# Edge-sum phase of the graph convolution: batched loading of window indices on the vector engine, and building the side sort's one-hot columns half a turn ahead

A Trainium2 kernel in raw Bass, reviewed for correctness before it was run.

## The reference

~~~python
import numpy as np
import jax
import jax.numpy as jnp
def _softmax(x, axis=-1):
    return jax.nn.softmax(x, axis=axis)
def _gelu(x):
    return jax.nn.gelu(x, approximate=True)
def _silu(x):
    return jax.nn.silu(x)
def _sigmoid(x):
    return jax.nn.sigmoid(x)
def _layernorm(x, axis=-1, eps=1e-05):
    m = jnp.mean(x, axis=axis, keepdims=True)
    v = jnp.var(x, axis=axis, keepdims=True)
    return (x - m) / jnp.sqrt(v + eps)
def _scatter_add(tgt, idx, src, axis=0):
    return tgt.at[idx].add(src)
def _segment_sum(src, seg, n):
    return jax.ops.segment_sum(src, seg, n)
kernel_name = 'mk_gnn_ffn_d2_gnn_r32_d3ac1d'
def setup_inputs(seed: int=0):
    np.random.seed(seed)
    _w = jnp.asarray
    def _rec_inputs():
        import jax
        import jax.numpy as jnp
        _gk = jax.random.key(seed)
        x = -0.0003713 + 1 * jax.random.normal(jax.random.fold_in(_gk, 1), (3125, 256), jnp.float32)
        src = jax.random.randint(jax.random.fold_in(_gk, 2), (50000,), 0, 3125, jnp.int32)
        dst = jnp.minimum((3125 * jax.random.uniform(jax.random.fold_in(_gk, 3), (50000,)) ** 2.0).astype(jnp.int32), 99999)
        _o = jnp.argsort(dst, stable=True)
        src = src[_o]
        dst = dst[_o]
        return (x, src, dst)
    x, src, dst = _rec_inputs()
    def _L0_gnn_setup():
        import jax, jax.numpy as jnp
        import numpy as np
        N_NODES = 50000
        N_EDGES = 25000
        IN_FEATS = 256
        N_HIDDEN = 256
        def _degree_norms(src, dst, n_nodes):
            ones = jnp.ones(src.shape, jnp.float32)
            out_deg = jax.ops.segment_sum(ones, src, num_segments=n_nodes)
            in_deg = jax.ops.segment_sum(ones, dst, num_segments=n_nodes)
            norm_src = jax.lax.rsqrt(jnp.maximum(out_deg, 1.0))
            norm_dst = jax.lax.rsqrt(jnp.maximum(in_deg, 1.0))
            return (norm_src, norm_dst)
        def _graph_conv(h, W, b, src, dst, norm_src, norm_dst, activation):
            h = h * norm_src[:, None] @ W
            msg = h[src]
            agg = jax.ops.segment_sum(msg, dst, num_segments=h.shape[0])
            out = agg * norm_dst[:, None] + b
            if activation:
                out = jax.nn.relu(out)
            return out
        key = jax.random.key(seed)
        ks = jax.random.split(key, 8)
        scale_in = 1.0 / np.sqrt(IN_FEATS)
        scale_h = 1.0 / np.sqrt(N_HIDDEN)
        return {'features': jax.random.normal(ks[0], (N_NODES, IN_FEATS), jnp.float32), 'W0': jax.random.normal(ks[1], (IN_FEATS, N_HIDDEN), jnp.float32) * scale_in, 'b0': jnp.zeros((N_HIDDEN,), jnp.float32), 'W1': jax.random.normal(ks[2], (N_HIDDEN, N_HIDDEN), jnp.float32) * scale_h, 'b1': jnp.zeros((N_HIDDEN,), jnp.float32), 'W2': jax.random.normal(ks[3], (N_HIDDEN, N_HIDDEN), jnp.float32) * scale_h, 'b2': jnp.zeros((N_HIDDEN,), jnp.float32), 'src': jax.random.randint(ks[4], (N_EDGES,), 0, N_NODES, jnp.int32), 'dst': jax.random.randint(ks[5], (N_EDGES,), 0, N_NODES, jnp.int32)}
    _L0_gnn_all = _L0_gnn_setup()
    _L0_gnn_in = {k: v for k, v in _L0_gnn_all.items() if k in ('W0', 'b0', 'W1', 'b1', 'W2', 'b2')}
    del _L0_gnn_all
    def _L0_ffn_setup():
        import jax, jax.numpy as jnp
        import numpy as np
        B, S, H, F, E, K = (8, 128, 256, 512, 16, 2)
        EPS = 1e-05
        key = jax.random.key(seed)
        ks = jax.random.split(key, 9)
        sc = 0.02
        return {'x': jax.random.normal(ks[0], (B, S, H), dtype=jnp.float32), 'gate_w': jax.random.normal(ks[1], (H, E), dtype=jnp.float32) * sc, 'gate_b': jnp.zeros((E,), dtype=jnp.float32), 'w1': jax.random.normal(ks[2], (E, H, F), dtype=jnp.float32) * sc, 'b1': jnp.zeros((E, F), dtype=jnp.float32), 'w2': jax.random.normal(ks[3], (E, F, H), dtype=jnp.float32) * sc, 'b2': jnp.zeros((E, H), dtype=jnp.float32), 'gamma': jnp.ones((H,), dtype=jnp.float32), 'beta': jnp.zeros((H,), dtype=jnp.float32)}
    _L0_ffn_all = _L0_ffn_setup()
    _L0_ffn_in = {k: v for k, v in _L0_ffn_all.items() if k in ('gate_w', 'gate_b', 'w1', 'b1', 'w2', 'b2', 'gamma', 'beta')}
    del _L0_ffn_all
    def _L1_gnn_setup():
        import jax, jax.numpy as jnp
        import numpy as np
        N_NODES = 50000
        N_EDGES = 50000
        IN_DIM, OUT_DIM, N_HEADS = (256, 64, 4)
        EPS = 1e-12
        key = jax.random.key(seed)
        k1, k2, k3, k4, k5 = jax.random.split(key, 5)
        h = jax.random.normal(k1, (N_NODES, IN_DIM), dtype=jnp.float32)
        edge_index = jax.random.randint(k2, (2, N_EDGES), 0, N_NODES, dtype=jnp.int32)
        W = jax.random.normal(k3, (IN_DIM, OUT_DIM), dtype=jnp.float32) * 0.05
        Wl = jax.random.normal(k4, (N_HEADS, OUT_DIM), dtype=jnp.float32) * 0.05
        Wr = jax.random.normal(k5, (N_HEADS, OUT_DIM), dtype=jnp.float32) * 0.05
        b = jnp.zeros((OUT_DIM,), dtype=jnp.float32)
        return {'h': h, 'W': W, 'Wl': Wl, 'Wr': Wr, 'b': b, 'edge_index': edge_index}
    _L1_gnn_all = _L1_gnn_setup()
    _L1_gnn_in = {k: v for k, v in _L1_gnn_all.items() if k in ('W', 'Wl', 'Wr', 'b')}
    del _L1_gnn_all
    def _L1_ffn_setup():
        import jax, jax.numpy as jnp
        import numpy as np
        B, T, D, H, E = (16, 128, 256, 512, 8)
        key = jax.random.key(seed)
        ks = jax.random.split(key, 5)
        x = jax.random.normal(ks[0], (B, T, D), dtype=jnp.float32)
        gate_w = jax.random.normal(ks[1], (D, E), dtype=jnp.float32) * 0.02
        gate_b = jnp.zeros((E,), dtype=jnp.float32)
        W1 = jax.random.normal(ks[2], (E, D, H), dtype=jnp.float32) * 0.02
        b1 = jnp.zeros((E, H), dtype=jnp.float32)
        W2 = jax.random.normal(ks[3], (E, H, D), dtype=jnp.float32) * 0.02
        b2 = jnp.zeros((E, D), dtype=jnp.float32)
        return {'x': x, 'gate_w': gate_w, 'gate_b': gate_b, 'W1': W1, 'b1': b1, 'W2': W2, 'b2': b2}
    _L1_ffn_all = _L1_ffn_setup()
    _L1_ffn_in = {k: v for k, v in _L1_ffn_all.items() if k in ('gate_w', 'gate_b', 'W1', 'b1', 'W2', 'b2')}
    del _L1_ffn_all
    return {'x': x, 'src': src, 'dst': dst, 'L0_gnn_W0': _L0_gnn_in['W0'], 'L0_gnn_b0': _L0_gnn_in['b0'], 'L0_gnn_W1': _L0_gnn_in['W1'], 'L0_gnn_b1': _L0_gnn_in['b1'], 'L0_gnn_W2': _L0_gnn_in['W2'], 'L0_gnn_b2': _L0_gnn_in['b2'], 'L0_ffn_gate_w': _L0_ffn_in['gate_w'], 'L0_ffn_gate_b': _L0_ffn_in['gate_b'], 'L0_ffn_w1': _L0_ffn_in['w1'], 'L0_ffn_b1': _L0_ffn_in['b1'], 'L0_ffn_w2': _L0_ffn_in['w2'], 'L0_ffn_b2': _L0_ffn_in['b2'], 'L0_ffn_gamma': _L0_ffn_in['gamma'], 'L0_ffn_beta': _L0_ffn_in['beta'], 'L1_gnn_W': _L1_gnn_in['W'], 'L1_gnn_Wl': _L1_gnn_in['Wl'], 'L1_gnn_Wr': _L1_gnn_in['Wr'], 'L1_gnn_b': _L1_gnn_in['b'], 'L1_ffn_gate_w': _L1_ffn_in['gate_w'], 'L1_ffn_gate_b': _L1_ffn_in['gate_b'], 'L1_ffn_W1': _L1_ffn_in['W1'], 'L1_ffn_b1': _L1_ffn_in['b1'], 'L1_ffn_W2': _L1_ffn_in['W2'], 'L1_ffn_b2': _L1_ffn_in['b2']}
def reference(x, src, dst, L0_gnn_W0, L0_gnn_b0, L0_gnn_W1, L0_gnn_b1, L0_gnn_W2, L0_gnn_b2, L0_ffn_gate_w, L0_ffn_gate_b, L0_ffn_w1, L0_ffn_b1, L0_ffn_w2, L0_ffn_b2, L0_ffn_gamma, L0_ffn_beta, L1_gnn_W, L1_gnn_Wl, L1_gnn_Wr, L1_gnn_b, L1_ffn_gate_w, L1_ffn_gate_b, L1_ffn_W1, L1_ffn_b1, L1_ffn_W2, L1_ffn_b2):
    import jax
    import jax.numpy as jnp
    def _L0_gnn_ref(features, W0, b0, W1, b1, W2, b2, src, dst):
        import jax, jax.numpy as jnp
        import numpy as np
        N_NODES = 50000
        N_EDGES = 25000
        IN_FEATS = 256
        N_HIDDEN = 256
        def _degree_norms(src, dst, n_nodes):
            ones = jnp.ones(src.shape, jnp.float32)
            out_deg = jax.ops.segment_sum(ones, src, num_segments=n_nodes)
            in_deg = jax.ops.segment_sum(ones, dst, num_segments=n_nodes)
            norm_src = jax.lax.rsqrt(jnp.maximum(out_deg, 1.0))
            norm_dst = jax.lax.rsqrt(jnp.maximum(in_deg, 1.0))
            return (norm_src, norm_dst)
        def _graph_conv(h, W, b, src, dst, norm_src, norm_dst, activation):
            h = h * norm_src[:, None] @ W
            msg = h[src]
            agg = jax.ops.segment_sum(msg, dst, num_segments=h.shape[0])
            out = agg * norm_dst[:, None] + b
            if activation:
                out = jax.nn.relu(out)
            return out
        n = features.shape[0]
        norm_src, norm_dst = _degree_norms(src, dst, n)
        h = _graph_conv(features, W0, b0, src, dst, norm_src, norm_dst, True)
        h = _graph_conv(h, W1, b1, src, dst, norm_src, norm_dst, True)
        h = _graph_conv(h, W2, b2, src, dst, norm_src, norm_dst, False)
        return h
    def _L0_ffn_ref(x, gate_w, gate_b, w1, b1, w2, b2, gamma, beta):
        import jax, jax.numpy as jnp
        import numpy as np
        B, S, H, F, E, K = (8, 128, 256, 512, 16, 2)
        EPS = 1e-05
        gate_logits = x @ gate_w + gate_b
        topk_vals, topk_idx = jax.lax.top_k(gate_logits, K)
        topk_w = jax.nn.softmax(topk_vals, axis=-1)
        h = jax.nn.relu(jnp.einsum('bsh,ehf->bsef', x, w1) + b1)
        expert_out = jnp.einsum('bsef,efh->bseh', h, w2) + b2
        sel = jnp.take_along_axis(expert_out, topk_idx[:, :, :, None], axis=2)
        moe = jnp.sum(topk_w[..., None] * sel, axis=2)
        y = x + moe
        mu = jnp.mean(y, axis=-1, keepdims=True)
        var = jnp.var(y, axis=-1, keepdims=True)
        return (y - mu) / jnp.sqrt(var + EPS) * gamma + beta
    def _L1_gnn_ref(h, W, Wl, Wr, b, edge_index):
        import jax, jax.numpy as jnp
        import numpy as np
        N_NODES = 50000
        N_EDGES = 50000
        IN_DIM, OUT_DIM, N_HEADS = (256, 64, 4)
        EPS = 1e-12
        N = h.shape[0]
        H = Wl.shape[0]
        x = h @ W
        el = x @ Wl.T
        er = x @ Wr.T
        src, dst = (edge_index[0], edge_index[1])
        e = el[src] + er[dst]
        e = jnp.exp(jax.nn.leaky_relu(e, negative_slope=0.2))
        rowsum = jax.ops.segment_sum(e, src, num_segments=N)
        w = e / jnp.maximum(rowsum, EPS)[src]
        heads = [jax.ops.segment_sum(w[:, hd:hd + 1] * x[dst], src, num_segments=N) for hd in range(H)]
        out = jnp.stack(heads, axis=1)
        out = jax.nn.elu(out + b)
        return out.reshape(N, H * x.shape[1])
    def _L1_ffn_ref(x, gate_w, gate_b, W1, b1, W2, b2):
        import jax, jax.numpy as jnp
        import numpy as np
        B, T, D, H, E = (16, 128, 256, 512, 8)
        Bb, Tt, Dd = x.shape
        Ee = gate_w.shape[1]
        xf = x.reshape(-1, Dd)
        N = xf.shape[0]
        logits = xf @ gate_w + gate_b
        probs = jax.nn.softmax(logits, axis=-1)
        top2_vals, top2_idx = jax.lax.top_k(probs, 2)
        cw = jnp.zeros((N, Ee), dtype=xf.dtype).at[jnp.arange(N)[:, None], top2_idx].add(top2_vals)
        def step(acc, params):
            w1, bb1, w2, bb2, we = params
            h = jax.nn.gelu(xf @ w1 + bb1, approximate=False)
            y = h @ w2 + bb2
            return (acc + we[:, None] * y, None)
        out, _ = jax.lax.scan(step, jnp.zeros_like(xf), (W1, b1, W2, b2, cw.T))
        return out.reshape(Bb, Tt, Dd)
    edge_index = jnp.stack([src, dst])
    x = x + _L0_gnn_ref(_layernorm(x, axis=-1), L0_gnn_W0, L0_gnn_b0, L0_gnn_W1, L0_gnn_b1, L0_gnn_W2, L0_gnn_b2, src, dst)
    x = x + _L0_ffn_ref(_layernorm(x, axis=-1)[None], L0_ffn_gate_w, L0_ffn_gate_b, L0_ffn_w1, L0_ffn_b1, L0_ffn_w2, L0_ffn_b2, L0_ffn_gamma, L0_ffn_beta)[0]
    x = x + _L1_gnn_ref(_layernorm(x, axis=-1), L1_gnn_W, L1_gnn_Wl, L1_gnn_Wr, L1_gnn_b, edge_index)
    x = x + _L1_ffn_ref(_layernorm(x, axis=-1)[None], L1_ffn_gate_w, L1_ffn_gate_b, L1_ffn_W1, L1_ffn_b1, L1_ffn_W2, L1_ffn_b2)[0]
    return x
_drawn_inputs = setup_inputs
def setup_inputs(seed=0):
    import zlib
    import numpy as np
    out = dict(_drawn_inputs(seed))
    spreads = {'L0_gnn_b0': (0.0, 0.1),
     'L0_gnn_b1': (0.0, 0.1),
     'L0_gnn_b2': (0.0, 0.1),
     'L0_ffn_gate_b': (0.0, 0.1),
     'L0_ffn_b1': (0.0, 0.7),
     'L0_ffn_b2': (0.0, 0.1),
     'L0_ffn_gamma': (1.0, 0.2),
     'L0_ffn_beta': (0.0, 0.1),
     'L1_gnn_b': (0.0, 0.1),
     'L1_ffn_gate_b': (0.0, 0.8),
     'L1_ffn_b1': (0.0, 0.8),
     'L1_ffn_b2': (0.0, 0.647)}
    factors = {'L0_gnn_W0': 5.729,
     'L1_gnn_Wl': 7.346,
     'L1_ffn_gate_w': 4.067,
     'L1_ffn_W1': 5.893,
     'L1_ffn_W2': 5.5}
    for name, (base, spread) in spreads.items():
        noise = np.random.default_rng([zlib.crc32(name.encode()), seed]).standard_normal(out[name].shape)
        drawn = base * np.exp(spread * noise) if base else spread * noise
        out[name] = jnp.asarray(drawn.astype(out[name].dtype))
    for name, factor in factors.items():
        out[name] = (out[name] * factor).astype(out[name].dtype)
    return out
~~~

## The kernel before

This version passed the check below.

Parts that the change does not touch are left out, as marked.

~~~python
from contextlib import ExitStack
import concourse.bass as bass
from concourse import mybir
F32 = mybir.dt.float32
F16 = mybir.dt.float16
I32 = mybir.dt.int32
U32 = mybir.dt.uint32
ALU = mybir.AluOpType
ACT = mybir.ActivationFunctionType
AX = mybir.AxisListType
P = 128
D = 256
NODES = 3125
TILES = -(-NODES // P)
LAST = NODES - (TILES - 1) * P
EDGES = 50000
EP = 125
EM = EDGES // EP
EC = (EDGES + TILES * (P - 1)) // P + 1
EC = -(-EC // 16) * 16
FF = 512
E0, E1 = 16, 8
HEADS, HD = 4, 64
PM = 2 * TILES
RING = 5
EPS_LN = 1e-5
ROWSUM_EPS = 1e-12
GW = HD + 2 * HEADS
# ... lines 29 to 33 left out
class Chain:
    def __init__(self, eng, sem):
        self.eng, self.sem, self.n, self.term = eng, sem, 0, None
    def __call__(self, ins):
        self.n += 1
        ins.then_inc(self.sem, 1)
        self.eng.wait_ge(self.sem, self.n if self.term is None else self.term + self.n)
    def loop(self, count, per):
        start = self.n
        with self.eng.Fori(0, count) as i:
# ... lines 44 to 54 left out
def allocate(nc, ctx):
# ... lines 56 to 58 left out
    def sb(name, shape, dt=F32):
        return ctx.enter_context(nc.sbuf_tensor(name, shape, dt))
# ... lines 61 to 82 left out
    k.ps = ctx.enter_context(nc.psum_tensor("ps", [P, 8, 512], F32))
    return k
def phase(k, name):
    ctx = ExitStack()
    def sem(n):
        k.spent.append(k.nc.alloc_semaphore(f"{name}_{n}"))
        return k.spent[-1]
    sb = lambda n, s, d=F32: ctx.enter_context(k.nc.sbuf_tensor(f"{name}_{n}", s, d))
# ... lines 91 to 95 left out
def setup(k, x, src, dst, edge_src, edge_dst):
    nc = k.nc
    ctx, sem, sb = phase(k, "setup")
    with ctx:
# ... lines 100 to 117 left out
        def _(pool):
# ... lines 119 to 126 left out
            link(pool.iota(k.iota1[:], pattern=[[1, P]], base=1, channel_multiplier=0,
                           allow_small_or_imprecise_dtypes=True))
            link(pool.iota(k.iota_f[:], pattern=[[1, EC]], base=0, channel_multiplier=0,
                           allow_small_or_imprecise_dtypes=True))
            link(pool.iota(k.iota_h[:], pattern=[[1, EC]], base=0, channel_multiplier=0,
                           allow_small_or_imprecise_dtypes=True))
class Sort:
    def __init__(self, k, ctx, name, np_, m, buckets, c, key, node, slot, local, owner, pos=None, valid=None,
                 room=None, width=None):
        self.k, self.name, self.np_, self.m, self.buckets, self.c = k, name, np_, m, buckets, c
        self.key, self.node, self.slot, self.local, self.owner, self.pos, self.valid = key, node, slot, local, owner, pos, valid
        width = m if width is None else width
        self.width = width
        def sb(n, shape, dt=F32):
            return ctx.enter_context(k.nc.sbuf_tensor(f"{name}_{n}", shape, dt))
        def wide(n, dt=F32):
            if room is None:
                return sb(n, [P, width], dt)[0:np_, :]
            wide.at += width
            part = room[0:np_, wide.at - width:wide.at]
            return part if dt == F32 else part.bitcast(dt)
        wide.at = 0
        self.bucket, self.local1, self.part_a, self.part_b, self.chunk, self.lane = (
            wide(n) for n in ("bucket", "local1", "part_a", "part_b", "chunk", "lane"))
        self.mask, self.count, self.acc, self.zero = (wide(n) for n in ("mask", "count", "acc", "zero"))
        self.int_a, self.int_b = wide("int_a", I32), wide("int_b", I32)
        self.cnt, self.pad, self.inc, self.base = (sb(n, [P, 32]) for n in ("cnt", "pad", "inc", "base"))
# ... lines 154 to 156 left out
        self.slot_a, self.slot_b = ps[:, 6, 0:c], ps[:, 7, 0:c]
        self.pre, self.tot, self.tot_t = ps[0:np_, 3, 0:buckets], ps[0:np_, 3, 64:64 + buckets], ps[0:buckets, 3, 128:129]
        self.ends_ps, self.owner_ps = ps[0:buckets, 4, 0:1], ps[0:1, 5, 0:c]
        self.past = sb("past", [32, c])
# ... lines 161 to 163 left out
    def dve_keys(self, dve, link):
        k, m, buckets, c = self.k, self.m, self.buckets, self.c
        cut = slice(0, m)
        bucket, local1 = self.bucket[:, cut], self.local1[:, cut]
        int_a, int_b = self.int_a[:, cut], self.int_b[:, cut]
        if self.width > m:
            rest = slice(m, self.width)
            link(dve.memset(self.chunk[:, rest], -1.0))
            for a in (self.lane, self.part_a, self.part_b):
# ... lines 173 to 187 left out
        for b in link.loop(buckets, 1):
            link(dve.tensor_scalar(self.mask[:, cut], bucket, k.iota_f[0:self.np_, bass.ds(b, 1)], 0.0,
                                   ALU.is_equal, ALU.add, accum_out=self.cnt[0:self.np_, bass.ds(b, 1)]))
        dve.sem_inc(self.counted, 1)
        q = slice(0, self.np_)
        dve.wait_ge(self.totals, 1)
        link(dve.tensor_scalar(self.pad_i[q, 0:buckets], self.tot, 127.0, None, ALU.add))
# ... lines 195 to 200 left out
        link(dve.scalar_tensor_tensor(self.base[q, 0:buckets], self.pre, -1.0, self.base[q, 0:buckets], ALU.add, ALU.add))
        n = slice(0, buckets)
        link(dve.tensor_scalar(self.tot_i[n, :], self.tot_t, 127.0, None, ALU.add))
        link(dve.tensor_scalar(self.tot_i[n, :], self.tot_i[n, :], 7, None, ALU.logical_shift_right))
# ... lines 205 to 211 left out
    def pe_keys(self, pe):
        k, buckets = self.k, self.buckets
        pe.wait_ge(self.counted, 1)
        cnt, np_ = self.cnt[0:self.np_, 0:buckets], self.np_
        pe.matmul(self.pre, k.before[0:np_, 0:np_], cnt, start=True, stop=True)
        pe.matmul(self.tot, k.ones[0:np_, 0:np_], cnt, start=True, stop=True)
        pe.matmul(self.tot_t, cnt, k.ones[0:np_, 0:1], start=True, stop=True).then_inc(self.totals, 1)
        pe.wait_ge(self.tot_ready, 1)
        pe.matmul(self.ends_ps, k.upto[0:buckets, 0:buckets], self.tot_f[0:buckets, :], start=True,
# ... lines 221 to 224 left out
    RANK_LINKS = 3
    def dve_rank(self, dve, link, b):
        cut, q = slice(0, self.m), slice(0, self.np_)
        mask, count = self.mask[:, cut], self.count[:, cut]
        link(dve.tensor_scalar(mask, self.bucket[:, cut], self.k.iota_f[q, bass.ds(b, 1)], None, ALU.is_equal))
        link(dve.tensor_tensor_scan(count, mask, self.zero[:, cut], self.base[q, bass.ds(b, 1)], ALU.add, ALU.add))
        dve.sem_inc(self.scanned, 1)
        link(dve.copy_predicated(self.acc[:, cut], mask.bitcast(I32), count))
    def dve_places(self, dve, link):
        cut = slice(0, self.m)
        where = self.int_a[:, cut] if self.pos is None else self.pos
        link(dve.tensor_copy(where, self.acc[:, cut]))
        link(dve.tensor_scalar(self.int_b[:, cut], where, 7, None, ALU.logical_shift_right))
        link(dve.tensor_copy(self.chunk[:, cut], self.int_b[:, cut]))
        link(dve.tensor_scalar(self.int_b[:, cut], where, 127, None, ALU.bitwise_and))
        link(dve.tensor_copy(self.lane[:, cut], self.int_b[:, cut]))
        if self.valid is not None:
            link(dve.scalar_tensor_tensor(self.chunk[:, cut], self.chunk[:, cut], 1.0, self.valid, ALU.add, ALU.mult))
            link(dve.tensor_scalar(self.chunk[:, cut], self.chunk[:, cut], -1.0, None, ALU.add))
    def dve_slots(self, dve, link):
        low = self.k.slot_low[:, 0:self.c]
        link(dve.tensor_copy(self.slot, self.slot_b))
        link(dve.tensor_scalar(low, self.slot, 255, None, ALU.bitwise_and))
        link(dve.tensor_copy(self.local, low))
        link(dve.tensor_scalar(self.slot, self.slot, 8, None, ALU.logical_shift_right))
        link(dve.scalar_tensor_tensor(self.slot, self.slot_a, 4.0, self.slot, ALU.mult, ALU.add))
class Columns:
    def __init__(self, k, sort, sem, sb, ring):
        self.k, self.s, self.ring = k, sort, ring
        self.lane_hot = sb("lane_hot", [P, ring, P], F16)
        self.lanes = sb("lanes", [P, ring, 2, P], F16)
        self.chunks = sb("chunks", [P, ring, sort.c], F16)
        self.lane_ready, self.parts_ready, self.chunk_ready, self.used = (
            sem(n) for n in ("lane_ready", "parts_ready", "chunk_ready", "used"))
    def dve(self, dve, i, r):
        s, q, col = self.s, slice(0, self.s.np_), bass.ds(self.at + i * self.ring + r, 1)
        dve.wait_ge(self.used, i * self.ring + (r + 1))
        dve.tensor_scalar(self.lane_hot[q, r, :], self.k.iota_h[q, 0:P], s.lane[:, col], None,
                          ALU.is_equal).then_inc(self.lane_ready, 1)
        dve.tensor_scalar(self.chunks[q, r, :], self.k.iota_h[q, 0:s.c], s.chunk[:, col], None,
                          ALU.is_equal).then_inc(self.chunk_ready, 1)
    def act(self, act, i, r):
        s, q, col = self.s, slice(0, self.s.np_), bass.ds(self.at + i * self.ring + r, 1)
        act.wait_ge(self.lane_ready, i * self.ring + (r + 1))
        act.activation(self.lanes[q, r, 0, :], self.lane_hot[q, r, :], ACT.Copy, scale=s.part_a[:, col])
        act.activation(self.lanes[q, r, 1, :], self.lane_hot[q, r, :], ACT.Copy,
                       scale=s.part_b[:, col]).then_inc(self.parts_ready, 1)
    def pe(self, pe, i, r):
        s, q = self.s, slice(0, self.s.np_)
        pe.wait_ge(self.chunk_ready, i * self.ring + (r + 1))
        pe.wait_ge(self.parts_ready, i * self.ring + (r + 1))
        pe.matmul(s.slot_a, self.lanes[q, r, 0, :], self.chunks[q, r, :], start=False, stop=False, skip_group_check=True)
        pe.matmul(s.slot_b, self.lanes[q, r, 1, :], self.chunks[q, r, :], start=False, stop=False,
                  skip_group_check=True).then_inc(self.used, 1)
    at = 0
    def pe_clear(self, pe, outs=()):
        for out in (self.s.slot_a, self.s.slot_b, *outs):
            pe.matmul(out, self.k.zero_h[:, :], self.k.iota_h[:, 0:out.shape[1]], start=True, stop=False,
                      skip_group_check=True)
    def pe_close(self, pe, outs=()):
        for out in (self.s.slot_a, self.s.slot_b, *outs):
            last = pe.matmul(out, self.k.zero_h[:, :], self.k.iota_h[:, 0:out.shape[1]], start=False, stop=True,
                             skip_group_check=True)
        return last
def sort_whole(k, s, ring, other=None, degree=None):
    nc = k.nc
    ctx, sem, sb = phase(k, s.name + "_sort")
    with ctx:
        s.signals(sem)
        columns = Columns(k, s, sem, sb, ring)
        chain, placed = sem("chain"), sem("placed")
        if other is not None:
            other.signals(lambda n: sem("other_" + n))
            hist_l, local_ready = sb("hist_l", [P, ring, P], F16), sem("local_ready")
            hist_w = k.hist_w[0:s.np_, :].rearrange("p (m w) -> p m w", w=TILES)
            hist = k.ps[:, 2, 0:TILES]
        outs = () if other is None else (hist,)
        q = slice(0, s.np_)
        block = ctx.enter_context(nc.Block())
        @block.vector
        def _(dve):
            link = Chain(dve, chain)
            s.dve_keys(dve, link)
            if other is not None:
                other.dve_keys(dve, link)
                wide = [s.np_, s.m, TILES]
                link(dve.tensor_scalar(other.local1[:, 0:s.m], other.local1[:, 0:s.m], -1.0, None, ALU.add))
                link(dve.tensor_tensor(hist_w, k.iota_h[q, 0:TILES].unsqueeze(1).to_broadcast(wide),
# ... lines 313 to 315 left out
            s.dve_places(dve, link)
            with dve.Fori(0, s.m // ring) as i:
                for r in range(ring):
                    columns.dve(dve, i, r)
                    if other is not None:
                        dve.tensor_scalar(hist_l[q, r, :], k.iota_h[q, 0:P], other.local1[:, bass.ds(i * ring + r, 1)],
                                          None, ALU.is_equal).then_inc(local_ready, 1)
            dve.wait_ge(placed, 1)
# ... lines 324 to 327 left out
        def _(act):
            with act.Fori(0, s.m // ring) as i:
                for r in range(ring):
                    columns.act(act, i, r)
        @block.tensor
        def _(pe):
            pe.sem_inc(columns.used, ring)
            s.pe_keys(pe)
            if other is not None:
                other.pe_keys(pe)
            columns.pe_clear(pe, outs)
            with pe.Fori(0, s.m // ring) as i:
                for r in range(ring):
                    if other is not None:
                        pe.wait_ge(local_ready, i * ring + (r + 1))
                        pe.matmul(hist, hist_l[q, r, :], hist_w[:, bass.ds(i * ring + r, 1), :], start=False, stop=False,
                                  skip_group_check=True)
                    columns.pe(pe, i, r)
            columns.pe_close(pe, outs).then_inc(placed, 1)
def finish_sort(k, s):
    ctx, sem, sb = phase(k, s.name + "_finish")
# ... lines 349 to 374 left out
def moments(k, name, src):
    nc = k.nc
    ctx, sem, sb = phase(k, name)
    with ctx:
# ... lines 379 to 397 left out
        def _(act):
            act.wait_ge(chain, 2 * TILES + 2)
            act.activation(var[:], var[:], ACT.Sqrt).then_inc(rooted, 1)
def conv_dense(k, n, table, weight, bias_prev):
    nc, ps = k.nc, k.ps
    ctx, sem, sb = phase(k, f"dense{n}")
    with ctx:
# ... lines 405 to 413 left out
        def _(sp):
# ... lines 415 to 417 left out
            with sp.Fori(0, TILES) as t:
                sp.wait_ge(row_ready, t + (1 + RING))
                sp.dma_start(table[bass.ds(t * P, P), :], k.rows[:, bass.ds(t, 1), :]).then_inc(stored, 16)
            sp.wait_ge(stored, 16 * TILES)
        @block.vector
# ... lines 423 to 466 left out
                        last = pe.transpose(flips[r][:, half * P:(half + 1) * P],
                                            act_out[:, r, half * P:(half + 1) * P], k.ident[:])
                    last.then_inc(flipped, 1)
                for r in range(RING):
                    pe.wait_ge(turned_back, i * RING + (r + 1 + RING))
                    pe.wait_ge(row_ready, i * RING + bank_free(r, 2))
                    for half in range(2):
                        last = pe.matmul(prods[r], turned[:, r, half * P:(half + 1) * P], w[:, half, :],
                                         start=(half == 0), stop=(half == 1))
                    last.then_inc(multiplied, 1)
def conv_sum(k, n, table, side):
    nc, ps = k.nc, k.ps
    ctx, sem, sb = phase(k, f"sum{n}")
    with ctx:
        G, HALF, BANKS = 16, 8, 4
        W = D + 1
        msg = k.rows_room[:, 0:G * W].rearrange("p (g w) -> p g w", w=W)
        hot = k.rows_room[:, G * W:G * (W + P)].rearrange("p (g w) -> p g w", w=P)
        idx = sb("idx", [P, G], I32)
        idx_ready, hot_ready, summed, added, issued, ones_ready = (
            sem(x) for x in ("idx_ready", "hot_ready", "summed", "added", "issued", "ones_ready"))
        gathered = [sem(f"gathered{r}") for r in range(G)]
        sums = [ps[:, r % BANKS, 0:W] for r in range(G)]
        turns = EC // G
        assert side.width == 2 * HALF * turns and TILES <= turns
        columns = None
        if n:
            columns = Columns(k, side, sem, sb, HALF)
            columns.at = (n - 1) * HALF * turns
        chain = sem("chain")
        block = ctx.enter_context(nc.Block())
        @block.scalar
        def _(act):
            with act.Fori(0, turns) as i:
                for r in range(G):
                    act.wait_ge(summed, i * G + (r + 1))
                    act.copy(idx[:, r:r + 1], k.src_slot[:, bass.ds(i * G + r, 1)]).then_inc(idx_ready, 1)
                    if n and r % 2:
                        columns.act(act, i, r // 2)
        @block.gpsimd
        def _(pool):
            with pool.Fori(0, turns) as i:
                for r in range(G):
                    pool.wait_ge(idx_ready, i * G + (r + 1))
                    pool.sem_inc(issued, 1)
                    pool.indirect_dma_start(out=msg[:, r, 0:D], out_offset=None, in_=table[:, :],
                                            in_offset=bass.IndirectOffsetOnAxis(ap=idx[:, r:r + 1], axis=0)
                                            ).then_inc(gathered[r], 16)
        @block.vector
        def _(dve):
            def make_hot(i, r, more=0):
                dve.wait_ge(summed, i * G + (r + more + 1))
                dve.tensor_scalar(hot[:, r, :], k.iota1[:], k.src_local[:, bass.ds(i * G + (r + more), 1)], None,
                                  ALU.is_equal).then_inc(hot_ready, 1)
            def add(i, r):
                window = dve.value_load(k.win_dst[0:1, bass.ds(i * G + r, 1)], min_val=0, max_val=TILES - 1)
                here = k.h[:, bass.ds(window, 1), :]
                dve.wait_ge(summed, i * G + (r + 1 + G))
                dve.wait_ge(added, i * G + (r + BANKS))
                dve.tensor_tensor(here, here, sums[r], ALU.add).then_inc(added, 1)
            dve.sem_inc(added, BANKS)
            dve.memset(msg[:, :, D:W], 1.0).then_inc(ones_ready, 1)
            link = Chain(dve, chain)
            for r in range(HALF):
                dve.wait_ge(summed, r + 1)
                dve.tensor_scalar(hot[:, r, :], k.iota1[:], k.src_local[:, r:r + 1], None, ALU.is_equal).then_inc(hot_ready, 1)
            for i in link.loop(turns, 0 if n else side.RANK_LINKS):
                for r in range(HALF):
                    make_hot(i, r + HALF)
                    add(i, r)
                    if n and r % 2:
                        columns.dve(dve, i, r // 2)
                if not n:
                    side.dve_rank(dve, link, i)
                for r in range(HALF):
                    make_hot(i, r, G)
                    add(i, r + HALF)
                    if n and r % 2:
                        columns.dve(dve, i, (HALF + r) // 2)
        @block.tensor
        def _(pe):
            pe.sem_inc(summed, G)
            if n:
                pe.sem_inc(columns.used, HALF)
            if n == 1:
                columns.pe_clear(pe)
            pe.wait_ge(ones_ready, 1)
            with pe.Fori(0, turns) as i:
                for r in range(G):
                    pe.wait_ge(hot_ready, i * G + (r + 1))
                    pe.wait_ge(added, i * G + (r + 1))
                    pe.wait_ge(gathered[r], i * 16 + 16)
                    pe.matmul(sums[r], hot[:, r, :], msg[:, r, :], start=True, stop=True).then_inc(summed, 1)
                    if n and r % 2:
                        columns.pe(pe, i, r // 2)
            if n == 2:
                columns.pe_close(pe)
def conv_finish(k, bias_last):
    nc = k.nc
    ctx, sem, sb = phase(k, "finish")
    with ctx:
        bias = sb("bias", [P, D])
        loaded, chain = sem("loaded"), sem("chain")
# ... lines 570 to 574 left out
        def _(dve):
# ... lines 576 to 583 left out
            dve.wait_ge(chain, 1 + TILES)
def norm_dense(k, name, weight, width, result, table=None, xn_table=None, clear=None):
    nc, ps = k.nc, k.ps
    ctx, sem, sb = phase(k, name)
    with ctx:
# ... lines 589 to 591 left out
        xn_stored = [sem(f"xn_stored{r}") for r in range(RING)]
        flips, prods = [ps[:, r % 4, 0:D] for r in range(RING)], [ps[:, 4 + r % 4, 0:width] for r in range(RING)]
        block = ctx.enter_context(nc.Block())
        if xn_table is not None:
            @block.sync
            def _(sp):
                sp.sem_inc(kept, RING)
                with sp.Fori(0, TILES // RING) as i:
# ... lines 600 to 602 left out
                    for r in range(RING):
                        sp.wait_ge(xn_stored[r], i * 16 + 16)
                        sp.sem_inc(kept, 1)
        if table is not None:
            @block.sync
            def _(sp):
                with sp.Fori(0, TILES) as t:
                    sp.wait_ge(row_ready, t + (1 + RING))
                    sp.dma_start(table[bass.ds(t * P, P), :], result[:, bass.ds(t, 1), :]).then_inc(stored, 16)
                sp.wait_ge(stored, 16 * TILES)
        @block.vector
# ... lines 614 to 655 left out
class Moe:
    def __init__(self, k, ctx, name, experts, chunks, gate_w, gate_b, w1, b1, w2, b2):
        sb = lambda n, s, d=F32: ctx.enter_context(k.nc.sbuf_tensor(f"{name}_{n}", s, d))
# ... lines 659 to 670 left out
        self.small = ctx.enter_context(k.nc.semaphore(f"{name}_small"))
        self.big = ctx.enter_context(k.nc.semaphore(f"{name}_big"))
def load_experts(k, eng, moe, first, last):
    for_expert = k.big[:].rearrange("p (e w) -> p e w", w=2048)
    with eng.Fori(first, last) as e:
        eng.dma_start(for_expert[:, bass.ds(e, 1), 0:1024].rearrange("p o (k f) -> p (o k) f", f=FF),
                      moe.w1[bass.ds(e, 1), :, :].rearrange("o (k p) f -> p (o k) f", p=P)).then_inc(moe.big, 16)
        eng.dma_start(for_expert[:, bass.ds(e, 1), 1024:2048].rearrange("p o (k f) -> p (o k) f", f=D),
                      moe.w2[bass.ds(e, 1), :, :].rearrange("o (k p) f -> p (o k) f", p=P)).then_inc(moe.big, 16)
def load_small(k, eng, moe):
    with k.nc.allow_non_contiguous_dma(reason="the bias of a hidden unit goes to the unit's partition"):
        eng.dma_start(moe.gate[:], moe.gate_w.rearrange("(k p) e -> p k e", p=P)).then_inc(moe.small, 16)
        eng.dma_start(moe.gate_bias[:], moe.gate_b.partition_broadcast(P)).then_inc(moe.small, 16)
        eng.dma_start(moe.b1_t[:].rearrange("p e f -> p (e f)"),
                      moe.b1.rearrange("e (f p) -> p (e f)", p=P)).then_inc(moe.small, 16)
        eng.dma_start(moe.b2_sb[:], moe.b2[:, :]).then_inc(moe.small, 16)
SMALL_LOADS = 64
def prefetch(k, name, jobs):
# ... lines 689 to 695 left out
def choose(k, moe, softmax_first, key, node, valid):
# ... lines 697 to 699 left out
    with ctx:
# ... lines 701 to 716 left out
        def _(dve):
# ... lines 718 to 729 left out
            for t in range(TILES):
                dve.max(top[:, t, :], moe.score[:, t, :]).then_inc(chain, 1)
            link.n += TILES
            dve.wait_ge(chain, link.n)
            for t in range(TILES):
                dve.max_index(which[:, t, :], top[:, t, :], moe.score[:, t, :]).then_inc(chain, 1)
            link.n += TILES
            dve.wait_ge(chain, link.n)
# ... lines 738 to 740 left out
            else:
                dve.tensor_tensor(moe.weight[:, :, 1], top[:, :, 1], top[:, :, 0], ALU.subtract).then_inc(ready, 1)
                dve.wait_ge(powered, 1)
                link(dve.tensor_scalar(peak[:], moe.weight[:, :, 1], 1.0, None, ALU.add))
# ... lines 745 to 756 left out
def experts(k, moe, xn_table, y_table, func):
    nc, ps = k.nc, k.ps
    ctx, sem, sb = phase(k, moe.name + "_experts")
    with ctx:
        U = 8
        KD, KF = D // P, FF // P
# ... lines 763 to 771 left out
        block = ctx.enter_context(nc.Block())
        def owner(eng, i, r):
            return eng.value_load(moe.owner[0:1, bass.ds(i * U + r, 1)], min_val=0, max_val=moe.e - 1)
        @block.sync
# ... lines 776 to 993 left out
def gat_sum(k, table, rows, acc, room):
    nc, ps = k.nc, k.ps
    ctx, sem, sb = phase(k, "gat_sum")
    with ctx:
        G, W = 8, HEADS * HD + HEADS
# ... lines 999 to 1011 left out
        def _(act):
            act.sem_inc(hot_back, 2)
            with act.Fori(0, turns) as i:
                for h in range(2):
                    act.wait_ge(val_ready, i * 2 + (h + 1))
# ... lines 1017 to 1025 left out
        def _(pool):
            with pool.Fori(0, turns) as i:
                for h in range(2):
                    pool.wait_ge(idx_ready, i * 2 + (h + 1))
                    pool.sem_inc(issued, 1)
                    for c in range(G):
                        pool.indirect_dma_start(out=msg[:, h, c, :], out_offset=None, in_=table[:, :],
                                                in_offset=bass.IndirectOffsetOnAxis(ap=idx[:, h, c:c + 1], axis=0)
                                                ).then_inc(gathered[h], 16)
        @block.tensor
        def _(pe):
            pe.sem_inc(scored, 2)
            pe.sem_inc(summed, 2 * G)
            with pe.Fori(0, turns) as i:
                for h in range(2):
                    pe.wait_ge(hot_ready, i * 2 + (h + 1))
# ... lines 1042 to 1048 left out
                    for c in range(G):
                        window = pe.value_load(k.win_src[0:1, bass.ds((i * 2 + h) * G + c, 1)], min_val=0, max_val=TILES - 1)
                        last = pe.matmul(left[:, c * HEADS:(c + 1) * HEADS], hot_t[:, h, c, :],
                                         rows[:, bass.ds(window, 1), HD + HEADS:GW], start=True, stop=True)
                    last.then_inc(scored, 1)
                    pe.wait_ge(val_ready, i * 2 + (h + 1 + 2))
# ... lines 1055 to 1058 left out
        def _(dve):
            dve.sem_inc(z_ready, 1)
            dve.sem_inc(val_ready, 2)
            dve.sem_inc(added, 4)
            with dve.Fori(0, turns) as i:
                for h in range(2):
                    dve.wait_ge(summed, (i * 2 + h) * G + G)
# ... lines 1066 to 1081 left out
                    for c in range(G):
                        window = dve.value_load(k.win_src[0:1, bass.ds((i * 2 + h) * G + c, 1)], min_val=0, max_val=TILES - 1)
                        here = acc[:, bass.ds(window, 1), :]
                        dve.wait_ge(summed, (i * 2 + h) * G + (c + 1 + 2 * G))
                        dve.wait_ge(added, (i * 2 + h) * G + (c + 4))
# ... lines 1087 to 1106 left out
            v4 = v3.rearrange("p t (n d) -> p t n d", d=HD)
            link(dve.tensor_scalar(inv[:], acc[:, :, D:D + HEADS], ROWSUM_EPS, None, ALU.max))
            link(dve.reciprocal(inv[:], inv[:]))
            link(dve.tensor_tensor(v4, v4, inv[:].unsqueeze(3).to_broadcast(wide), ALU.mult))
            dve.wait_ge(loaded, 16)
            link(dve.tensor_tensor(v4, v4, b[:].unsqueeze(1).unsqueeze(1).to_broadcast(wide), ALU.add))
            dve.tensor_scalar(tmp, v3, 0.0, None, ALU.min).then_inc(ready, 1)
            dve.wait_ge(ready, 1)
            dve.wait_ge(powered, 1)
            link(dve.scalar_tensor_tensor(v3, v3, 0.0, tmp, ALU.max, ALU.add))
            link(dve.scalar_tensor_tensor(k.x[:], v3, -1.0, k.x[:], ALU.add, ALU.add))
def write_out(k, out):
    nc = k.nc
    ctx, sem, sb = phase(k, "out")
    with ctx:
        stored = sem("stored")
        block = ctx.enter_context(nc.Block())
        @block.sync
        def _(sp):
            sp.dma_start(out[0:(TILES - 1) * P, :].rearrange("(t p) d -> p t d", p=P),
                         k.x[:, 0:TILES - 1, :]).then_inc(stored, 16)
            sp.dma_start(out[(TILES - 1) * P:NODES, :], k.x[0:LAST, TILES - 1, :]).then_inc(stored, 16)
            sp.wait_ge(stored, 32)
SORT_BUFFERS = 12
H_SIZE, ROWS_SIZE, SIDE_SIZE = TILES * (D + 1), TILES * D, SORT_BUFFERS * EC
EARLY = (E0 * 2048 - H_SIZE - ROWS_SIZE - SIDE_SIZE) // 2048
def mixture(k, moe, xn_table, y_table, func, softmax_first, result, add_norm):
    nc = k.nc
    moments(k, moe.name + "_ln", k.x)
    norm_dense(k, moe.name + "_gate", moe.gate, moe.e, moe.score[:], xn_table=xn_table)
    with ExitStack() as ctx:
        key = ctx.enter_context(nc.sbuf_tensor(moe.name + "_key", [P, TILES, 2], I32))
        node = ctx.enter_context(nc.sbuf_tensor(moe.name + "_node", [P, TILES, 2], I32))
        valid = ctx.enter_context(nc.sbuf_tensor(moe.name + "_valid", [P, TILES, 2], F32))
        local = ctx.enter_context(nc.sbuf_tensor(moe.name + "_local", [P, moe.c], F32))
        choose(k, moe, softmax_first, key[:], node[:], valid[:])
        flat = lambda a: a.rearrange("p t j -> p (t j)")
        with ExitStack() as sort_ctx:
            s = Sort(k, sort_ctx, moe.name, P, PM, moe.e, moe.c, flat(key[:]), flat(node[:]), moe.slot[:, 0:moe.c],
                     local[:], moe.owner[:], pos=flat(moe.pos[:]), valid=flat(valid[:]))
            sort_whole(k, s, 5)
    experts(k, moe, xn_table, y_table, func)
    combine(k, moe, y_table, result, add_norm)
def build(nc, t, out):
    with ExitStack() as ctx:
        k = allocate(nc, ctx)
        table = nc.dram_tensor("conv_table", (TILES * P, D), F32, kind="Internal").ap()
        end = E0 * 2048
        k.h = k.big[:, end - H_SIZE:end].rearrange("p (t d) -> p t d", d=D + 1)
        k.rows_room = k.big[:, end - H_SIZE - ROWS_SIZE:end - H_SIZE]
        k.rows = k.rows_room.rearrange("p (t d) -> p t d", d=D)
        side_room = k.big[:, end - H_SIZE - ROWS_SIZE - SIDE_SIZE:end - H_SIZE - ROWS_SIZE]
        xn_table = nc.dram_tensor("xn_table", (TILES * P, D), F32, kind="Internal").ap()
        y_table = nc.dram_tensor("y_table", (C0 * P, D), F32, kind="Internal").ap()
        gat_table = nc.dram_tensor("gat_table", (TILES * P, GW), F32, kind="Internal").ap()
        moe0, moe1 = (Moe(k, ctx, f"moe{n}", e, c, *(t[f"L{n}_ffn_{w}"] for w in ("gate_w", "gate_b", *names)))
                      for n, e, c, names in ((0, E0, C0, ("w1", "b1", "w2", "b2")), (1, E1, C1, ("W1", "b1", "W2", "b2"))))
        at = E1 * 2048
        y_all = k.big[:, at:at + TILES * D].rearrange("p (t d) -> p t d", d=D)
        at += TILES * D
        acc = k.big[:, at:at + TILES * (D + HEADS)].rearrange("p (t d) -> p t d", d=D + HEADS)
        at += TILES * (D + HEADS)
        gat_rows = k.big[:, at:at + TILES * GW].rearrange("p (t d) -> p t d", d=GW)
        at += TILES * GW
        w_all = k.big[:, at:at + 2 * GW].rearrange("p (h d) -> p h d", d=GW)
        prefetch(k, "weights0", [lambda sp: load_small(k, sp, moe0), lambda sp: load_small(k, sp, moe1),
                                 lambda sp: load_experts(k, sp, moe0, 0, EARLY)])
        with ExitStack() as side_ctx:
            k.edge_src, k.edge_dst = (side_ctx.enter_context(nc.sbuf_tensor(n, [EP, EM], I32)) for n in ("edge_src", "edge_dst"))
            side = Sort(k, side_ctx, "src", EP, EM, TILES, EC, k.edge_src[:], k.edge_dst[:], k.dst_slot[:, 0:EC], k.dst_local[:, 0:EC],
                        k.win_src[:], room=side_room, width=EC)
            with ExitStack() as main_ctx:
                room = k.big[:, end - H_SIZE - ROWS_SIZE:end]
                k.hist_w = room[:, SORT_BUFFERS * EM:].bitcast(F16)[:, 0:EM * TILES]
                main = Sort(k, main_ctx, "dst", EP, EM, TILES, EC, k.edge_dst[:], k.edge_src[:], k.src_slot[:],
                            k.src_local[:, 0:EC], k.win_dst[:], room=room)
                setup(k, t["x"], t["src"], t["dst"], k.edge_src, k.edge_dst)
                sort_whole(k, main, 8, other=side, degree=k.deg_out[:])
            root_degree(k, "root_out", k.deg_out[:])
            moments(k, "ln0", k.x)
            for n in range(3):
                conv_dense(k, n, table, t[f"L0_gnn_W{n}"], t[f"L0_gnn_b{n - 1}"] if n else None)
                conv_sum(k, n, table, side)
                if n == 0:
                    root_degree(k, "root_in", k.deg_in[:], counts=k.h[:, :, D], places=side)
            finish_sort(k, side)
        conv_finish(k, t["L0_gnn_b2"])
        recycle(k)
        prefetch(k, "rest0", [lambda sp: load_experts(k, sp, moe0, EARLY, E0)])
        mixture(k, moe0, xn_table, y_table, ACT.Relu, False, y_all, True)
        recycle(k)
        moments(k, "ln_y", y_all)
        add_scaled_norm(k, y_all, t["L0_ffn_gamma"], t["L0_ffn_beta"])
        moments(k, "ln2", k.x)
        gat_weights(k, t["L1_gnn_W"], t["L1_gnn_Wl"], t["L1_gnn_Wr"], w_all)
        norm_dense(k, "gat_dense", w_all, GW, gat_rows, table=gat_table, clear=acc)
        gat_sum(k, gat_table, gat_rows, acc, k.big[:, E1 * 2048:E1 * 2048 + TILES * D])
        gat_finish(k, acc, y_all, t["L1_gnn_b"])
# ... lines 1205 to 1208 left out
def kernel(**inputs):
# ... lines 1210 to 1214 left out
    for name, a in inputs.items():
        a = np.ascontiguousarray(a)
        arrays[f"in_{name}"] = a
        aps[name] = nc.dram_tensor(f"in_{name}", a.shape, mybir.dt.from_np(a.dtype), kind="ExternalInput").ap()
    out = nc.dram_tensor("out_x", (NODES, D), F32, kind="ExternalOutput").ap()
    build(nc, aps, out)
    result = run_bass_kernel_spmd(nc, [arrays], core_ids=[0])
    return result.results[0]["out_x"]
~~~

## The change

The change shortens the vector engine's part of `conv_sum`. The sixteen window numbers of a turn are read into registers by one batched load at the top of the turn, instead of one `value_load` before each add. The side sort's one-hot columns are now built half a turn before the scalar and tensor engines use them, with four columns built in front of the loop and each column issued before the add of its step. The side sort's buffers grow by four columns, so the last turn's look-ahead reads prepared padding.

~~~diff
--- before.py
+++ after.py
@@ -247,25 +247,29 @@
         link(dve.tensor_scalar(low, self.slot, 255, None, ALU.bitwise_and))
         link(dve.tensor_copy(self.local, low))
         link(dve.tensor_scalar(self.slot, self.slot, 8, None, ALU.logical_shift_right))
         link(dve.scalar_tensor_tensor(self.slot, self.slot_a, 4.0, self.slot, ALU.mult, ALU.add))
+def owners(k, eng, table, first, count, top):
+    _, values = k.nc.values_load_multi_w_load_instructions(table[0:1, bass.ds(first, count)], engines=(eng.engine,),
+                                                           min_val=0, max_val=top)
+    return values
 class Columns:
     def __init__(self, k, sort, sem, sb, ring):
         self.k, self.s, self.ring = k, sort, ring
         self.lane_hot = sb("lane_hot", [P, ring, P], F16)
         self.lanes = sb("lanes", [P, ring, 2, P], F16)
         self.chunks = sb("chunks", [P, ring, sort.c], F16)
         self.lane_ready, self.parts_ready, self.chunk_ready, self.used = (
             sem(n) for n in ("lane_ready", "parts_ready", "chunk_ready", "used"))
-    def dve(self, dve, i, r):
-        s, q, col = self.s, slice(0, self.s.np_), bass.ds(self.at + i * self.ring + r, 1)
-        dve.wait_ge(self.used, i * self.ring + (r + 1))
+    def dve(self, dve, i, r, ahead=0):
+        s, q, col = self.s, slice(0, self.s.np_), bass.ds(i * self.ring + (self.at + r + ahead), 1)
+        dve.wait_ge(self.used, i * self.ring + (r + ahead + 1))
         dve.tensor_scalar(self.lane_hot[q, r, :], self.k.iota_h[q, 0:P], s.lane[:, col], None,
                           ALU.is_equal).then_inc(self.lane_ready, 1)
         dve.tensor_scalar(self.chunks[q, r, :], self.k.iota_h[q, 0:s.c], s.chunk[:, col], None,
                           ALU.is_equal).then_inc(self.chunk_ready, 1)
     def act(self, act, i, r):
-        s, q, col = self.s, slice(0, self.s.np_), bass.ds(self.at + i * self.ring + r, 1)
+        s, q, col = self.s, slice(0, self.s.np_), bass.ds(i * self.ring + (self.at + r), 1)
         act.wait_ge(self.lane_ready, i * self.ring + (r + 1))
         act.activation(self.lanes[q, r, 0, :], self.lane_hot[q, r, :], ACT.Copy, scale=s.part_a[:, col])
         act.activation(self.lanes[q, r, 1, :], self.lane_hot[q, r, :], ACT.Copy,
                        scale=s.part_b[:, col]).then_inc(self.parts_ready, 1)
@@ -487,9 +491,9 @@
             sem(x) for x in ("idx_ready", "hot_ready", "summed", "added", "issued", "ones_ready"))
         gathered = [sem(f"gathered{r}") for r in range(G)]
         sums = [ps[:, r % BANKS, 0:W] for r in range(G)]
         turns = EC // G
-        assert side.width == 2 * HALF * turns and TILES <= turns
+        assert side.width == HALF * 2 * turns + HALF // 2 and TILES <= turns
         columns = None
         if n:
             columns = Columns(k, side, sem, sb, HALF)
             columns.at = (n - 1) * HALF * turns
@@ -517,10 +521,9 @@
             def make_hot(i, r, more=0):
                 dve.wait_ge(summed, i * G + (r + more + 1))
                 dve.tensor_scalar(hot[:, r, :], k.iota1[:], k.src_local[:, bass.ds(i * G + (r + more), 1)], None,
                                   ALU.is_equal).then_inc(hot_ready, 1)
-            def add(i, r):
-                window = dve.value_load(k.win_dst[0:1, bass.ds(i * G + r, 1)], min_val=0, max_val=TILES - 1)
+            def add(i, r, window):
                 here = k.h[:, bass.ds(window, 1), :]
                 dve.wait_ge(summed, i * G + (r + 1 + G))
                 dve.wait_ge(added, i * G + (r + BANKS))
                 dve.tensor_tensor(here, here, sums[r], ALU.add).then_inc(added, 1)
@@ -529,21 +532,24 @@
             link = Chain(dve, chain)
             for r in range(HALF):
                 dve.wait_ge(summed, r + 1)
                 dve.tensor_scalar(hot[:, r, :], k.iota1[:], k.src_local[:, r:r + 1], None, ALU.is_equal).then_inc(hot_ready, 1)
+                if n and r % 2:
+                    columns.dve(dve, 0, r // 2)
             for i in link.loop(turns, 0 if n else side.RANK_LINKS):
+                windows = owners(k, dve, k.win_dst, i * G, G, TILES - 1)
                 for r in range(HALF):
                     make_hot(i, r + HALF)
-                    add(i, r)
                     if n and r % 2:
-                        columns.dve(dve, i, r // 2)
+                        columns.dve(dve, i, (HALF + r) // 2)
+                    add(i, r, windows[r])
                 if not n:
                     side.dve_rank(dve, link, i)
                 for r in range(HALF):
                     make_hot(i, r, G)
-                    add(i, r + HALF)
                     if n and r % 2:
-                        columns.dve(dve, i, (HALF + r) // 2)
+                        columns.dve(dve, i, r // 2, HALF)
+                    add(i, r + HALF, windows[r + HALF])
         @block.tensor
         def _(pe):
             pe.sem_inc(summed, G)
             if n:
@@ -1127,9 +1133,10 @@
                          k.x[:, 0:TILES - 1, :]).then_inc(stored, 16)
             sp.dma_start(out[(TILES - 1) * P:NODES, :], k.x[0:LAST, TILES - 1, :]).then_inc(stored, 16)
             sp.wait_ge(stored, 32)
 SORT_BUFFERS = 12
-H_SIZE, ROWS_SIZE, SIDE_SIZE = TILES * (D + 1), TILES * D, SORT_BUFFERS * EC
+SIDE_WIDTH = EC + 4
+H_SIZE, ROWS_SIZE, SIDE_SIZE = TILES * (D + 1), TILES * D, SORT_BUFFERS * SIDE_WIDTH
 EARLY = (E0 * 2048 - H_SIZE - ROWS_SIZE - SIDE_SIZE) // 2048
 def mixture(k, moe, xn_table, y_table, func, softmax_first, result, add_norm):
     nc = k.nc
     moments(k, moe.name + "_ln", k.x)
@@ -1173,9 +1180,9 @@
                                  lambda sp: load_experts(k, sp, moe0, 0, EARLY)])
         with ExitStack() as side_ctx:
             k.edge_src, k.edge_dst = (side_ctx.enter_context(nc.sbuf_tensor(n, [EP, EM], I32)) for n in ("edge_src", "edge_dst"))
             side = Sort(k, side_ctx, "src", EP, EM, TILES, EC, k.edge_src[:], k.edge_dst[:], k.dst_slot[:, 0:EC], k.dst_local[:, 0:EC],
-                        k.win_src[:], room=side_room, width=EC)
+                        k.win_src[:], room=side_room, width=SIDE_WIDTH)
             with ExitStack() as main_ctx:
                 room = k.big[:, end - H_SIZE - ROWS_SIZE:end]
                 k.hist_w = room[:, SORT_BUFFERS * EM:].bitcast(F16)[:, 0:EM * TILES]
                 main = Sort(k, main_ctx, "dst", EP, EM, TILES, EC, k.edge_dst[:], k.edge_src[:], k.src_slot[:],
~~~

## The check

The check is the build for the chip, then a run in the instruction-level simulator with its race detector on. The run must end, and the outputs must be finite and agree with the reference within bounds. The ways it can end:

A. it passes
B. a data race: two accesses to the same memory (SBUF, PSUM or DRAM) that nothing orders, a PSUM bank conflict among them
C. a semaphore race: a wait that different increments can meet, or an increment or clear that is not ordered with a wait and can change what the wait sees
D. deadlock or hang: instructions wait on each other for ever, whether the build finds the cycle, the simulator stops, or the run times out
E. NaN or inf turns up in an output or on the way
F. wrong values: finite, but they differ from the reference by more than the check allows
G. a read of memory that was never written or still holds another tile's data, or an access out of bounds
H. the build refuses the kernel: no space, an operand or instruction that the hardware rules do not allow, or a check of the builder such as low-precision accumulation
I. the chip stops the program with an error

## The review, before the run

Constants: EC = 416, EM = 400, `turns` = 26, G = 16, HALF = 8, BANKS = 4. The `Columns` ring has 8 slots, with `at` = 0 for n = 1 and 208 for n = 2.

**Column order and counts.** The prologue builds columns 0..3. Trip i then builds 8i+4..8i+7, followed by 8i+8..8i+11. The sequence is monotone with no gap, so `lane_ready` and `chunk_ready` still count columns in order. Each ends at 4 + 208 = 212. ACT and PE wait for at most 208, so the four surplus increments have no waiter. `hot_ready` already had such a surplus (424 against 416).

**Ring reuse.** `dve.wait_ge(self.used, i * self.ring + (r + ahead + 1))` starts from PE's `sem_inc(columns.used, ring)` of 8.
- With `ahead` = 8, slot r of trip i+1 waits for 8i+r+9, which means PE has finished column (i, r).
- PE waited for `parts_ready`, so ACT had already read `lane_hot`. `lanes` and `chunks` are covered by the same chain.
- The last wait is 25·8+12 = 212 and `used` reaches 216, so it is met.

**Deadlock, since the column now precedes the add.**
- First half, step r: the column waits for PE column (i-1, 4+r//2). That PE step needs only columns and adds that DVE issued in the previous trip.
- Second half, r = 7: the column waits for PE column (i, 3), behind matmul (i, 7). That matmul needs `added` ≥ 16i+8, so adds through (i, 3), all issued in the first half. Its column was built in the prologue or the previous trip.
- ACT blocks at step 9 on column (i, 4). DVE issues that after add (i, 0), whose gather depends only on ACT step 0. No cycle was found.
- The prologue waits `used` ≥ 1..4 are met by PE's initial increment.

**Look-ahead reads.** For n = 1 the surplus columns are 208..211, which are real data. For n = 2 they are 416..419, which needs width 420. `SIDE_WIDTH` = 420 and the assert gives 8·2·26+4 = 420. `dve_keys` fills `slice(m, self.width)` of `chunk`, `lane`, `part_a` and `part_b`, so 400..419 are initialised. ACT and PE never use the surplus hot rows, so the slot sums are unchanged.

**Layout.** Twelve buffers of 420 give 5040 words, exactly `SIDE_SIZE`. The side room starts at 32768-6425-6400-5040 = 14903. `EARLY` stays 7, and its weights end at 14336. The main sort's room and `hist_w` do not move.

**End of phase.** The last column pair is not awaited before its SBUF is released. The last four adds into `k.h`, and the last surplus `hot` write, were already not awaited in the version that passed. The block exit must therefore already order such writes.

**PSUM.** The sums stay in banks 0..3 under `added` and `summed`. The slot accumulators stay in banks 6 and 7. No engine pair on a bank changes.

**Window values.** `win_dst` is finished in an earlier phase, and `dve_rank` of the side sort does not write it. The slice `bass.ds(i * G, 16)` ends at 416. `windows[r]` and `windows[r + HALF]` match the old indices.

**Least trusted place.** This is `owners`. `values_load_multi_w_load_instructions` is not used in any shown line. It must accept a loop-dependent slice and return a flat list. Sixteen values stay live across the turn, beside the loop counter and the many `i * G + c` expressions. If the vector engine's registers run out, the build refuses the kernel. The old body already held sixteen loads, but with short lives. Nothing shown proves exhaustion.

A 0.70, B 0.06, C 0.03, D 0.04, E 0.01, F 0.03, G 0.02, H 0.10, I 0.01

Forecast: A

## The result

The version passed the check.

## Which parts matter

Each of these was run through the same check:

- the change without its part at lines 491 to 491 (from `assert side.width == 2 * HALF * turns and TILES <= turns`) of the kernel before: was refused by the build ("AssertionError:  /   line 1227, in kernel: build(nc, aps, out) /   line 1196, in build: conv_sum(k, n, table, side)")

## Why

The version passed, so what needs explaining is why the reordered vector stream keeps its counts, its ring and its reads intact.

**Column order.** The prologue calls `columns.dve(dve, 0, r // 2)` for odd r below 8 and builds columns 0 to 3. Trip i adds 8i+4 to 8i+7 in its first half. In its second half it adds 8i+8 to 8i+11 through `columns.dve(dve, i, r // 2, HALF)`. The sequence has no gap or repeat, so the nth `lane_ready` or `chunk_ready` increment still stands for the nth column. Over 26 trips each reaches 212, and the largest wait is 208.

**Ring reuse.** `dve.wait_ge(self.used, i * self.ring + (r + ahead + 1))` carries `ahead`. With PE's initial 8, a wait for 8i+r+9 means that column (i, r) has been multiplied. PE had waited on `parts_ready`, so ACT had also read that slot of `lane_hot`.
- Had `ahead` been left out of this wait, the vector engine could have overwritten a slot still to be read (not run).
- Had `HALF` been added to r instead, the ring index would have been 8 to 11 in a ring of 8 (not run).

**Progress.** In vector program order, the second-half column stands after `make_hot(i, r, G)` and before the add of the same step. `make_hot` already waits for matmul (i, r). The column wait adds only PE's column (i, r // 2), which follows that matmul for odd r. At r = 7 the matmul needs `added` ≥ 16i+8, hence adds through (i, 3), and these come earlier in the vector stream. PE's column (i, 3) was built in the prologue or in the trip before. In the first half, the column at odd r waits for PE's column (i-1, 4 + r // 2), whose adds and columns all come from earlier trips. Neither column wait points forward.

**Reads past the old end.** For n = 2, `columns.at` is 208, so the last look-ahead reads columns 416 to 419. `SIDE_WIDTH = EC + 4` makes the side buffers 420 wide. `rest = slice(m, self.width)` covers 400 to 419: the shown line sets `chunk` there, and the loop beside it takes `lane`, `part_a` and `part_b`. At the old width of 416 the reads would have run past the buffers (not run).

**The part that was removed.** With the old line 491 back, the build stopped with an AssertionError under line 1196, the `conv_sum` call. The new width of 420 does not equal 2·8·26 = 416. This shows that the assertion is evaluated and that assert and width had to change together. It does not test the look-ahead reads, because that build stopped before any simulation.

**Room.** Twelve buffers of 420 words start at word 14903 of `k.big`. `EARLY` stays 7, so the prefetched experts end at 14336.

**Window numbers.** `owners` reads sixteen entries at i·16, and `windows[r]` and `windows[r + HALF]` pick the same entries as the old `value_load`. The passing build shows that the helper accepts a loop-dependent slice and that the registers suffice.

The evidence does not settle how many registers remain, what the builder does about the unawaited increments at the end of the phase, or how much time is saved. Apart from the assertion, no part was removed and run alone.

## On a chip

The simulator pass does not show that the turn is shorter on the chip, and nothing shown times it. By the Trainium skill's page "PSUM — Partial Sum Buffer", two engines on one bank and quadrant at once raise an error on hardware; by the code, `added` and `summed` still separate PE's writes from the vector engine's reads in banks 0 to 3, so the change opens no new pairing there.

## The review in hindsight

The forecast was right. The deciding step was the count of columns and of `used`: 0..3, then 8i+4..8i+7 and 8i+8..8i+11, with the last wait 212 against a final 216. The width sum of 420 against column 419 closed the out-of-range read. The deadlock walk at r = 7 named the correct add, (i, 3).

The place named as least trusted, the batched load in `owners`, was a fair choice: the helper appears in no other shown line, and the printed code does not settle it.

One statement is inaccurate. The review says "The last four adds into `k.h`" were not awaited. `dve.wait_ge(added, i * G + (r + BANKS))` starts from 4, so the last add waits for 419, which means that all 415 earlier adds are done. Only the final add has no later wait on `added` in the phase. The slip does not touch the conclusion.

## What to carry to other kernels

When a producer is moved ahead in a ring, follow the look-ahead through three places separately: the data column, the free-slot wait and the ring slot. The first two must advance by the look-ahead, and the slot must be the new item's place in the sequence modulo the ring size; here the slot moves by four, modulo 8, in both halves. Then take the last trip's largest index and compare it with the buffer width and with any assertion on that width; here the old assertion with the new width was refused by the build. Finally place each moved wait against the other engine's program order, to see that nothing it waits for depends on work that stands after it in its own stream.
